# A change to a kernel

A Trainium2 kernel in raw Bass. Each change is traced through the code before it is run; then its result is given, and at the end why.

## The inputs

From the reference program:

~~~python
kernel_name = 'mk_gnn_resnorm_d4_gnn_r16_a76f2f'
~~~

The reference program's inputs, by name, type and shape:

~~~text
x: float32 [6250, 256]
src: int32 [100000]
dst: int32 [100000]
edge_attr_128: float32 [100000, 128]
edge_weight: float32 [100000]
L0_gnn_W: float32 [256, 256]
L0_gnn_b: float32 [256]
L1_gnn_W1: float32 [256, 256]
L1_gnn_b1: float32 [256]
L1_gnn_W2: float32 [256, 256]
L1_gnn_b2: float32 [256]
L1_gnn_eps: float32 []
L1_gnn_gamma: float32 [256]
L1_gnn_beta: float32 [256]
L2_gnn_eps: float32 [1]
L2_gnn_W1: float32 [256, 256]
L2_gnn_b1: float32 [256]
L2_gnn_g1: float32 [256]
L2_gnn_be1: float32 [256]
L2_gnn_W2: float32 [256, 256]
L2_gnn_b2: float32 [256]
L2_gnn_g2: float32 [256]
L2_gnn_be2: float32 [256]
L3_gnn_w_W: float32 [256, 256]
L3_gnn_w_b: float32 [256]
L3_gnn_ew_W: float32 [128, 256]
L3_gnn_ew_b: float32 [256]
L3_gnn_a_W: float32 [768, 1]
L3_gnn_a_b: float32 [1]
~~~

## The kernel

This version passes the check below. Parts that the changes do not touch are left out, as marked.

~~~python
from contextlib import ExitStack
import concourse.bass as bass
from concourse import mybir
P = 128
ALU = mybir.AluOpType
ACT = mybir.ActivationFunctionType
F32 = mybir.dt.float32
I32 = mybir.dt.int32
BF16 = mybir.dt.bfloat16
F32R = mybir.dt.float32r
U8 = mybir.dt.uint8
AX_X = mybir.AxisListType.X
N_NODES = 6250
N_EDGES = 100000
D = 256
D_EDGE = 128
KC = D // P
T = -(-N_NODES // P)
LAST = N_NODES - (T - 1) * P
NPAD = T * P
COLS = 784
EP = N_EDGES // COLS
TAIL = N_EDGES - EP * COLS
EVEN = EP // 16 * 16
SLOPE = 0.2
LN_EPS = 1e-5
BN_EPS = 1e-5
G = 8
RG = 4
R = G * RG
BIN = 16
FULL = BIN * P
SLOTS = T * BIN
SUMS = SLOTS + T
GROUPS = SLOTS // G
ROUNDS = (T - 1) // 2
PADS = T * FULL - N_EDGES
MOST_SLOTS = (N_EDGES + T * (P - 1)) // P
ITERS = -(-MOST_SLOTS // R)
SLOTS3 = ITERS * R
GROUPS3 = SLOTS3 // G
RG3 = 5
R3 = G * RG3
HALF = G // 2
FRONT = P
LIST = FRONT + T * FULL + P
SPARE = P * COLS - N_EDGES
NO_EDGE = -100000.0
PAD_STEP = 9
assert PAD_STEP * (5 * P - 1) < N_NODES
UC = 7
CH = SLOTS // UC
CB = T // UC
RS = 3
WS = 2 * D
RINGS = (RS, RS, RG, RG3)
assert PADS >= 0 and CH <= P and CH % BIN == 0 and GROUPS % RG == 2 and 2 * G == BIN and R == 2 * BIN
assert N_EDGES // P + T <= SLOTS3 and (N_EDGES + T * P) // P <= SLOTS3 <= UC * P
SC = 7
SG = 4
DITERS = COLS // (SC * SG)
EC = 4
RN = 32
SITERS = -(-COLS // RN)
ES = RN // EC
AR = 4
MARKED = 31
MARKED_END = 40
RANKED = T + 1
RSTEPS = 4
RC = 8
RB = RN // RC
NO_NODE = 8191
# ... lines 74 to 80 stand in the diff
JOB_LAG = 3
JOBS_INSIDE = ITERS - JOB_LAG
assert RG3 > JOB_LAG and ITERS % RG3 == 1 and ITERS > 2 * RG3
assert T % 2 and all((2 * j + 3) * BIN + 2 * j + 2 <= R * (j + JOB_LAG) for j in range(JOBS_INSIDE))
assert JOBS_INSIDE == ROUNDS - 1 == NJ - 2
assert EP == P - 1 and 0 < TAIL < COLS and TAIL % EC == 0 and SB * (NB - 1) + 1 == T and NB % 2 and DITERS * SC * SG == COLS
assert COLS % RN == RN // 2 and ES % 2 == 0 and ES % AR == 0 and RB % 2 == 0
assert NJ == SITERS
RING_TILE = T - R3
OWN_FIRST_BATCH = RING_TILE // SB
def wait(eng, sem, n):
    if not isinstance(n, int) or n > 0:
        eng.wait_ge(sem, n)
def rounds(eng, n, body, first=True):
    if first:
        body(0)
    with eng.Fori(1 if first else 0, n) as i:
        body(i)
def batches(eng, body):
    body(0, 0, SB)
    body(1, 1, SB)
    with eng.Fori(1, (NB - 1) // 2) as i:
        for q in range(2):
            body(i * 2 + q, q, SB)
    body(NB - 1, 0, 1)
def staggered(eng, ahead, behind):
    def body(b, q, nt):
        ahead(b, q, nt)
        if not isinstance(b, int) or b > 0:
            behind(b - 1, 1 - q, SB)
    batches(eng, body)
    behind(NB - 1, 0, 1)
def in_job(j):
    return 1 if isinstance(j, int) and j == NJ - 1 else 2
def places(j):
    n = in_job(j)
    return slice(2 * j, 2 * j + n) if isinstance(j, int) else bass.ds(j * 2, n)
def all_jobs(eng, body):
    body(0)
    with eng.Fori(1, NJ - 1) as j:
        body(j)
    body(NJ - 1)
def all_rounds(eng, body):
    for r in range(-1, ROUNDS):
        body(r)
def quarters(r):
    return range(2, RG) if isinstance(r, int) and r < 0 else range(RG)
def group_of(r, k):
    return r * RG + (k + 2)
def bin_of(r, k):
    return r * 2 + (1 + k // 2)
def sums_until(layer, r, k):
    return r * (2 * BIN + 2) + (layer * SUMS + (BIN + 1) * (1 + k // 2) + (k % 2) * (G + 1))
def all_rounds_3(eng, body):
    for i in range(ITERS):
        body(i, i // RG3, i % RG3)
def ring_uses(layer, n):
    return sum(len(range(n, GROUPS, RINGS[i])) for i in range(layer) if n < RINGS[i])
def ring_place(layer, g):
    return (g + 1) % RS if layer < 2 else g % RG
def ring_group_3(b, u, k):
    return b, u * RG + k
def edge_rounds(eng, edge_round):
    for i in range(SITERS):
        edge_round(i)
def last_round(i):
    return isinstance(i, int) and i == SITERS - 1
def steps_in(i):
    return ES // 2 if last_round(i) else ES
def ranks_in(i):
    return RB // 2 if last_round(i) else RB
def attr_loads(n):
    return 1 if n * EC < TAIL else 2
def attr_landed(n):
    return 16 * sum(attr_loads(m) for m in range(n % AR, n + 1, AR))
def batch(body, b):
    if 0 <= b < NB:
        body(b, b % 2, min(SB, T - b * SB))
def own_batch(n):
    return (n + OWN_FIRST_BATCH) % NB
def each_batch(body, first=0, end=NB):
    for b in range(first, end):
        body(b, b % 2, min(SB, T - b * SB))
def gnn_program(nc, a, out):
    with ExitStack() as ctx:
        def sb(name, shape, dt=F32):
            return ctx.enter_context(nc.sbuf_tensor(name, shape, dt))
        table = [nc.dram_tensor(f"table{i}", [NPAD, w], F32).ap() for i, w in enumerate((WS, WS, D, HW))]
        rec_src = nc.dram_tensor("rec_src", [LIST + SPARE, 4], F32).ap()
        rec_dst = nc.dram_tensor("rec_dst", [LIST + SPARE, 2], F32).ap()
        def two_names(name, shape):
            with nc.sbuf_tensor(name, shape, F32) as whole:
                pass
            return whole, sb(name + "_parts", shape, F32R)
        X = sb("X", [P, T, D])
        ACC = sb("ACC", [P, T * D])
        ZT, ZT_parts = two_names("ZT", [P, T * HW])
        meta_src = sb("meta_src", [P, SLOTS, 4])
        meta_dst = sb("meta_dst", [P, SLOTS3, 2])
        tile_src = sb("tile_src", [P, SUMS + 1], I32)
        tile_dst = sb("tile_dst", [P, SUMS + 1], I32)
        reset = sb("reset", [P, SLOTS3])
        cslot = sb("cslot", [P, SLOTS3])
        sel_x, sel_x_parts = two_names("sel_x", [P, P])
        unit_at = sb("unit_at", [P, 2 * (UC + 1) + UC], I32)
        unit_tile = sb("unit_tile", [P, UC])
# ... lines 187 to 195 stand in the diff
        before = sb("before", [P, P])
        bias16 = sb("bias16", [P, 2, D], BF16)
        ones16 = sb("ones16", [P, P], BF16)
        col = sb("col", [P, 24])
        ends = sb("ends", [P, 3, 3, T])
        small = sb("small", [P, 6, T])
        s1 = sb("s1", [P, T])
        lin = sb("lin", [P, KC + 1])
        zsum = sb("zsum", [P, 2, 2, EC])
        endT = sb("endT", [P, 3, 4])
        tile_at = sb("tile_at", [P, 2, T], I32)
        next_key = sb("next_key", [P, 1], I32)
        unordered = sb("unordered", [P, 2])
        seen = sb("seen", [P, 1], I32)
        token = sb("token", [P, 1])
        lane_no = sb("lane_no", [P, 1])
        att = sb("att", [P, 5, G])
        runmax = sb("runmax", [P, 2, 1 + G])
        corr = sb("corr", [P, 2, G])
        rsum = sb("rsum", [P, 2, G])
        ev = sb("ev", [P, G])
        bias = sb("bias", [P, 2, G])
        mv = sb("mv", [P, KC, 8])
        acc3 = ACC[:, :].rearrange("p (t w) -> p t w", w=D)
        accd = acc3[:, :, 0:D]
        ht = ZT[:, :].rearrange("p (t w) -> p t w", w=HW)
        o = T * HW - R * HW
        ring = ZT[:, o:].rearrange("p (s w) -> p s w", w=HW)
        o = T * HW - RS * G * WS
        assert o >= 0
        ring_parts = ZT_parts[:, o:].rearrange("p (s w) -> p s w", w=WS)
        o += G * WS
        split_last = [ZT[:, o + q * 2 * WS:o + (q + 1) * 2 * WS].rearrange("p (i w) -> p i w", w=WS) for q in range(2)]
        o = T * HW - R3 * HW
        ring_3 = ZT[:, o:].rearrange("p (s w) -> p s w", w=HW)
        o = 0
        logit = ZT[:, o:o + G * P].rearrange("p (s e) -> p s e", e=P)
        o += G * P
        probT = ZT[:, o:o + G * P].rearrange("p (s e) -> p s e", e=P)
        assert o + G * P <= T * HW - R3 * HW
        sel = xT[:, :, :, :].rearrange("p q k n -> p q (k n)")[:, :, 0:G * P].rearrange("p b (s e) -> p b s e", e=P)
        sel_parts = xT_parts[:, :, :, :].rearrange("p q k n -> p q (k n)")[:, :, 0:G * P].rearrange("p b (s e) -> p b s e", e=P)
        other_out = z1[:, :].rearrange("p (q j d) -> p q j d", q=1, j=SB)
        other = z1[:, 0:G * P].rearrange("p (s e) -> p s e", e=P)
        rows_ = ZT[:, 0:15 * COLS].rearrange("p (r c) -> p r c", c=COLS)
        key = [rows_[:, 0].bitcast(I32), rows_[:, 1].bitcast(I32)]
        bucket, pos = rows_[:, 2], rows_[:, 3]
        run = [rows_[:, 4], rows_[:, 5]]
        weight_row = rows_[:, 6]
        rec_of = [rows_[:, 7].bitcast(I32), rows_[:, 8].bitcast(I32)]
        ibuf = rec_of[1]
        o = 3 * COLS
        steps = ZT[:, o:o + RANKED * RB * (RC + 1)].rearrange("p (s t c) -> p s t c", s=RB, t=RANKED)
        o += RANKED * RB * (RC + 1)
        found_rows = ZT[:, o:o + RC]
        assert o + RC <= 6 * COLS
        pay_src = ZT[:, 9 * COLS:13 * COLS].rearrange("p (c f) -> p c f", f=4)
        pay_dst = ZT[:, 13 * COLS:15 * COLS].rearrange("p (c f) -> p c f", f=2)
        pay = [pay_src, pay_dst]
        mask = ACC[:, 0:RANKED * COLS // 4].bitcast(U8).rearrange("p (b c) -> p b c", b=RANKED)
        o = RANKED * COLS // 4
        attr = ACC[:, o:o + AR * EC * D_EDGE].rearrange("p (b c d) -> p b c d", b=AR, d=D_EDGE)
        assert o + AR * EC * D_EDGE <= T * D
        sidx = z1[:, 0:SG * SC].bitcast(I32).rearrange("p (k c) -> p k c", k=SG)
        spay = z1[:, SG * SC:3 * SG * SC].rearrange("p (k c f) -> p k c f", k=SG, f=2)
        o = 15 * COLS
        below = ZT[:, o:o + 2 * SITERS + 2]
        o += 2 * SITERS + 2
        below_out = ZT[:, o:o + COLS // 2].bitcast(BF16)
        assert o + COLS // 2 <= T * HW and 2 * SITERS > T
        slot_no = reset
        later, giving, of_bin, of_place = [cslot[0:T, i * 64:i * 64 + T] for i in range(4)]
        row_key, row_units = ends[:, 0, 0, :], ends[:, 0, 1, :]
        row_starts, row_whole, row_flag = [ends[:, 1, j, :] for j in range(3)]
        row_filled, row_need, row_line = [ends[:, 2, j, :] for j in range(3)]
        row_from = small[:, 3, :]
        rank_base = small[:, 3:5, :].rearrange("p i t -> p (i t)")[:, 0:RANKED]
        one_hot = cslot[0:T, 0:SLOTS]
        one_hot_3 = cslot[0:T, :]
        cols = att[:, :, :].rearrange("p i g -> p (i g)")
# ... lines 276 to 278 left out
        job_xT = [None, z1[:, 0:2 * D], bc[:, 0:2, :].rearrange("p v d -> p (v d)")]
        job_z = z1[:, 2 * D:4 * D]
# ... lines 281 to 283 left out
        assert (UC + 1) * P * 4 <= T * HW - (RS - 1) * G * WS
# ... lines 285 to 288 left out
        rows_3.append(z1[:, 0:4 * P].rearrange("p (e f) -> p e f", f=4))
# ... lines 290 to 296 left out
        term = z1[:, 0:D].bitcast(BF16).rearrange("p (i d) -> p i d", i=2)
        left = z1[:, D:3 * D].rearrange("p (i d) -> p i d", i=2)
        split_rows = flat_dst[:, 400:400 + 2 * WS].rearrange("p (i w) -> p i w", w=WS)
        attrT = xT[:, :, :, :].rearrange("p q k n -> p (q k) n")
        first_xT = z1[:, 0:2 * D].rearrange("p (k n) -> p k n", k=KC)
# ... lines 302 to 304 left out
        table_at = [flat_dst[:, 400:400 + SUMS], z1[:, 128:128 + SUMS]]
# ... lines 306 to 384 left out
        def tiles(view, b, nt):
            return view[:, b * SB:b * SB + nt] if isinstance(b, int) else view[:, bass.ds(b * SB, nt)]
        def zt(b, k, n):
            if isinstance(b, int):
                o = b * SB * HW + k * min(SB, T - b * SB) * P
                return ZT[:, o:o + n]
            return ZT[:, bass.ds(b * (SB * HW) + k * (SB * P), n)]
# ... lines 392 to 394 left out
        def own_tiles(eng, which, at, most=T - 1):
            _, found = nc.values_load_multi_w_load_instructions(
                tile_at[0:1, which, at], engines=(eng,), min_val=0, max_val=most,
                skip_runtime_bounds_check_because="a place holds one of T tiles")
# ... lines 399 to 416 left out
        def _(sp):
# ... lines 418 to 429 left out
            sp.dma_start(ewW[:, :], a["L3_gnn_ew_W"]).then_inc(sem["weights_in"], 16)
# ... lines 431 to 519 left out
            def store_h(b, q, nt):
                found = own_tiles(mybir.EngineType.SP, 0, nodes_of(b, nt))
                wait(sp, sem["h_step"], b + 1)
                for j, t in enumerate(found):
                    at = b * SB + j
                    one = slice(at, at + 1) if isinstance(at, int) else bass.ds(at, 1)
                    sp.dma_start(table[3][bass.ds(t * P, P), :],
                                 ht[:, one, :].rearrange("p o w -> p (o w)")).then_inc(sem["table_in"], 16)
# ... lines 528 to 539 left out
        def _(pool):
# ... lines 541 to 637 left out
            def gather(layer):
                width = HW if layer == 3 else D
# ... lines 640 to 684 left out
        def _(act):
# ... lines 686 to 900 left out
            def bn_relu_0(b, q, nt):
                rows = tiles(acc3, b, nt).rearrange("p t d -> p (t d)")
# ... lines 903 to 937 left out
            def relu_rows(b, q, nt):
                wait(act, sem["y_psum"], b + (YB[3] + 1))
                nc.scalar.activation(tiles(ht, b, nt)[:, :, 0:D], node_rows_psum(nt), ACT.Relu,
# ... lines 941 to 1020 left out
        def _(pe):
# ... lines 1022 to 1104 left out
            for m in range(KC):
                mm = nc.tensor.transpose(ps[:, 6, m * P:(m + 1) * P], ewW[:, m * P:(m + 1) * P], ident[:, :])
# ... lines 1107 to 1123 left out
            def edge_z(i, u):
# ... lines 1125 to 1127 left out
                for j in range(EC):
                    o = ps[:, 2 + 2 * q + j // 2, (j % 2) * D:(j % 2 + 1) * D]
                    nc.tensor.matmul(o, ones16[:, :], bias16[:, 1, :], start=True, stop=False)
                    mm = nc.tensor.matmul(o, attrT[:, u % 4, j * P:(j + 1) * P], ewW[:, :], start=False, stop=True)
# ... lines 1132 to 1355 left out
        def _(dve):
# ... lines 1357 to 1706 left out
            def registers(tiles, at, n):
                _, found = nc.values_load_multi_w_load_instructions(
                    tiles[0:1, bass.ds(at, n)], engines=(mybir.EngineType.DVE,), min_val=0,
                    max_val=(T - 1) * D, skip_runtime_bounds_check_because="a slot's tile is one of T")
                return found
            def tile_sums(tiles, i, k):
                return registers(tiles, i * R + k * G, G)
# ... lines 1714 to 1841 left out
            dve.wait_ge(sem["eps_ready"], 1)
            aggregate_all(0, {0: rows_0, 1: scales_0, 3: parts_0})
            rows_0(NJ - 2)
            scales_0(NJ - 2)
            rows_0(NJ - 1)
            scales_0(NJ - 1)
            parts_0(NJ - 2)
            parts_0(NJ - 1)
            take_list(1)
            dve.wait_ge(sem["weights_in"], WEIGHTS[1])
            link(v.memset(bias16[:, 0, :], 0.0))
            link(v.tensor_copy(b2_term, bc[:, 0, :]))
            link(v.tensor_copy(bias16[0:1, 0, :], b2_term[0:1, :]))
            link(v.tensor_tensor(b2_left, bc[:, 0, :], b2_term, ALU.subtract))
            link(v.tensor_copy(b2_term, b2_left))
            link(v.tensor_copy(bias16[32:33, 0, :], b2_term[32:33, :]))
            link(v.tensor_tensor(b2_left, b2_left, b2_term, ALU.subtract))
            v.tensor_copy(bias16[64:65, 0, :], b2_left[64:65, :]).then_inc(sem["bias_split"], 1)
            dve.wait_ge(sem["acc_zeroed"], NJ)
            aggregate_all(1, {0: first_quarter_1, 1: second_quarter_1, 3: sums_1})
            y, z = NJ - 2, NJ - 1
            add_own(1, 1)(y)
            add_own(1, 1)(z)
            rows_1(y - 1)
            scales_1(y - 1)
            sums_1(y)
            rows_1(y)
            sums_1(z)
            scales_1(y)
            rows_1(z)
            scales_1(z)
            dve.wait_ge(sem["acc_zeroed"], 2 * NJ)
            aggregate_all(2, {0: add_own(2, 0), 3: column_stats})
            add_own(2, 0)(NJ - 2)
            add_own(2, 0)(NJ - 1)
            column_stats(NJ - 2)
            column_stats(NJ - 1)
            for which, (g, be) in enumerate(((G1, BE1), (G2, BE2))):
                def gather_stats(b, q, nt):
                    wait(dve, sem["z_sbuf"], b * 2 + 2 * (ZB["2b"] + 1))
                    n = nt * P if not isinstance(b, int) else min(nt * P, N_NODES - b * SB * P)
                    for m in range(KC):
                        v.bn_stats(stats[1][:, m, bass.ds(b, 1), :].rearrange("p o s -> p (o s)"),
                                   zt(b, m, n)).then_inc(sem["bn_in"], 1)
                if which == 1:
                    take_list_3()
                    batches(dve, gather_stats)
                    slot_tiles_3()
                dve.wait_ge(sem["bn_in"], (NJ + which * NB) * KC)
                for m in range(KC):
                    link(v.bn_aggr(mv[:, m, 0:2], stats[which][:, m, :, :].rearrange("p b s -> p (b s)")))
                v.tensor_scalar(mv[:, :, 2], mv[:, :, 1], BN_EPS, None, ALU.add).then_inc(sem["bn_var"], 1)
                dve.wait_ge(sem["bn_sqrt"], which + 1)
                link(v.reciprocal(mv[:, :, 4], mv[:, :, 3]))
                link(v.tensor_tensor(mv[:, :, 5], mv[:, :, 4], col[:, g:g + 2], ALU.mult))
                link(v.tensor_tensor(mv[:, :, 7], mv[:, :, 0], mv[:, :, 5], ALU.mult))
                v.tensor_tensor(mv[:, :, 6], col[:, be:be + 2], mv[:, :, 7], ALU.subtract).then_inc(sem["bn_scale"], 1)
                dve.wait_ge(sem["bn_scale"], which + 1)
            back_step, back_last = norm_steps("ln_step2", 2), norm_steps("ln_step3", 1)
            def back(b, q, nt):
                rows = x_rows(own_tiles(mybir.EngineType.DVE, 0, nodes_of(b, nt)))
                wait(dve, sem["back_psum"], b + 1)
                for j, x in enumerate(rows):
                    ins = v.tensor_tensor(tile_of(acc3, b, j), ps[:, 2 * q + j // 2, (j % 2) * D:(j % 2 + 1) * D], x, ALU.add)
                ins.then_inc(sem["back_used"], 1)
                wait(dve, sem["back_used"], b + 1)
                row_stats(3, back_step, b, norms(3)[:, q], [tile_of(acc3, b, j) for j in range(nt)])
            def rows_2(b, q, nt):
                one_over(3, back_last, b, norms(3)[:, q], nt, b + (ROWS[2] - 1))
            h_step = norm_steps("h_step", 1)
            def products(b, nt, out, vector, total):
                for j in range(nt):
                    t = b * SB + j
                    ins = v.scalar_tensor_tensor(out[:, j, :], tile_of(ht[:, :, 0:D], b, j), 1.0, bc[:, vector, :],
                                                 ALU.mult, ALU.mult, accum_out=total[:, t:t + 1])
                return ins
            other_total = ZT[:, D:T * HW:HW]
            def leaky_rows(b, q, nt):
                if b == 0:
                    dve.wait_ge(sem["weights_in"], WEIGHTS[3])
                dve.wait_ge(sem["y_psum"], b + (YB[3] + 1))
                h = tiles(ht, b, nt)[:, :, 0:D]
                dve.wait_ge(sem["h_relu"], b + 1)
                v.scalar_tensor_tensor(h, node_rows_psum(nt), SLOPE, h, ALU.mult, ALU.add).then_inc(sem["y_used"], 1)
            def other_products(b, q, nt):
                dve.wait_ge(sem["y_used"], b + (YB[3] + 1))
                h_step(b, products(b, nt, other_out[:, 0], 2, other_total))
            def own_products(n):
                b = own_batch(n)
                h_step(NB + n, products(b, min(SB, T - b * SB), own_out, 1, s1))
            for t in range(NB + 2):
                batch(back, t)
                batch(leaky_rows, t - 2)
                batch(rows_2, t)
                batch(other_products, t - 2)
            for n in range(NB):
                own_products(n)
            v.tensor_scalar(s1[:, :], s1[:, :], col[:, AB:AB + 1], None, ALU.add).then_inc(sem["s1_ready"], 1)
            link(v.tensor_scalar(cslot[0:T, :], slot_no[0:T, :], endT[0:T, 0, 1:2], None, ALU.is_ge))
            link(v.tensor_scalar(reset[0:T, :], slot_no[0:T, :], endT[0:T, 0, 0:1], None, ALU.is_ge))
            link(v.tensor_tensor(reset[0:T, :], reset[0:T, :], cslot[0:T, :], ALU.subtract))
            dve.wait_ge(sem["c_psum"], 1)
            v.tensor_copy(before[0:T, :], ps[0:T, 6, 0:P]).then_inc(sem["c_ready"], 1)
            h = SLOTS3 // 2
            for j in range(2):
                dve.wait_ge(sem["c_psum"], 2 + j)
                v.tensor_copy(cslot[:, j * h:(j + 1) * h], ps[:, 4 + j, 0:h]).then_inc(sem["c_ready"], 1)
            dve.wait_ge(sem["tile_ready"], 3)
            link(v.memset(reset[:, 0:1], -BIG))
            link(v.tensor_tensor(reset[:, 1:], tile_src[:, 1:SLOTS3], tile_src[:, 0:SLOTS3 - 1], ALU.not_equal))
            link(v.tensor_scalar(reset[:, 1:], reset[:, 1:], -BIG, None, ALU.mult))
            link(v.memset(wsum[:, :], 0.0))
            v.memset(runmax[:, :, :], FLOOR).then_inc(sem["c_ready"], 1)
            dve.wait_ge(sem["c_ready"], 4)
            dve.wait_ge(sem["table_in"], TABLE_IN[3])
            def edge_values(i, k, b, e):
                g = i * RG + k
                dve.wait_ge(*ring_filled_3(b, e))
                slots = bass.ds(i * R + k * G, G)
                wait(dve, sem["mask_part"], g * G)
                v.tensor_tensor(ev[:, :], ring_3[:, ring_slots_3(e), D], value_3[:, slots],
                                ALU.add).then_inc(sem["ev_ready"], 1)
                for j in range(G):
                    lane = meta_dst[:, bass.ds(i * R + (k * G + j), 1), 1:2].rearrange("p o f -> p (o f)")
                    v.tensor_scalar(other[:, j, :], iota[:, :], lane, None, ALU.not_equal).then_inc(sem["ne_ready"], 1)
            MAX_STEPS = 4
            def maxima(i, k, s):
                g, q = i * RG + k, k % 2
                slots = bass.ds(i * R + k * G, G)
                now = runmax[:, q, 1:1 + G]
                if s > 0:
                    wait(dve, sem["max_ready"], g * MAX_STEPS + s)
                if s == 0:
                    wait(dve, sem["t_psum"], g + 1)
                    v.tensor_copy(runmax[:, q, 0:1], runmax[:, 1 - q, G:G + 1])
                    v.tensor_reduce(att[:, 1, :], att_bank(q).rearrange("p (s e) -> p s e", e=P), AX_X,
                                    ALU.max).then_inc(sem["max_ready"], 1)
                elif s == 1:
                    v.scalar_tensor_tensor(att[:, 2, :], att[:, 1, :], FLOOR, cslot[:, slots], ALU.max,
                                           ALU.add).then_inc(sem["max_ready"], 1)
                elif s == 2:
                    v.tensor_tensor_scan(now, reset[:, slots], att[:, 2, :], runmax[:, q, 0:1], ALU.add,
                                         ALU.max).then_inc(sem["max_ready"], 1)
                elif s == 3:
                    v.tensor_tensor(bias[:, q, :], cslot[:, slots], now, ALU.subtract)
                    v.tensor_tensor(att[:, 3, :], runmax[:, q, 0:G], reset[:, slots], ALU.add).then_inc(sem["max_ready"], 1)
                elif s == 4:
                    wait(dve, sem["corr_ready"], g)
                    v.tensor_tensor(att[:, 4, :], att[:, 3, :], now, ALU.subtract).then_inc(sem["bias_ready"], 1)
            def after(i, k, n):
                return (i, k + n) if k + n < RG else (i + 1, k + n - RG)
            def attend(i, k, b, u, last):
                g, q = i * RG + k, k % 2
                into = tile_sums(tile_src, i, k)
                dve.wait_ge(sem["corr_ready"], g + 1)
                for j in range(G):
                    n = i * R + (3 * SUMS + k * G + j)
                    dst = Xf[:, bass.ds(into[j], D)]
                    if j % 2 == 0:
                        wait(dve, sem["summed"], slot_done(n, j))
                    wait(dve, sem["added"], n)
                    v.scalar_tensor_tensor(dst, dst, corr[:, q, j:j + 1], slot_sum(j), ALU.mult,
                                           ALU.add).then_inc(sem["added"], 1)
                    if 2 <= j <= MAX_STEPS + 2 and (not last or k + 2 < RG):
                        maxima(*after(i, k, 2), j - 2)
                    if j == 3 and (not last or k + 3 < RG):
# ... lines 2008 to 2082 left out
~~~

## The check

Each version is built for the chip and then run in the instruction-level simulator with its race detector on. The run must end, and the outputs must be finite and agree with the reference within bounds. A version can fail by a data race, a semaphore race, a deadlock, NaN or inf, wrong values, a read of memory that it has not written, or a refusal by the build. The simulator fills memory that was never written with NaN and refuses most reads of bytes that still belong to an earlier tile.

## Change 1, to the kernel above

~~~diff
--- before.py
+++ after.py
@@ -74,7 +74,7 @@
 FAR = 4096
 BIG = 1e30
 FLOOR = -1e20
-HW = D + 1
+HW = D + 8
 SB = 4
 NB = -(-T // SB)
 NJ = -(-T // 2)
@@ -187,9 +187,9 @@
         donor = sb("donor", [P, 2, 52], U8)
         W = sb("W", [P, 2 * KC, D])
         bc = sb("bc", [P, 3, D])
-        ewW = sb("ewW", [P, D])
         xT, xT_parts = two_names("xT", [P, 2, KC, SB * P])
         z1 = sb("z1", [P, SB * D])
+        ewW = z1[:, 3 * D:4 * D]
         ident = sb("ident", [P, P])
         iota = sb("iota", [P, P])
         ones = sb("ones", [P, P])
~~~

### Trace

1. The diff, hunk by hunk.
   - Hunk 1: `HW = D + 8` takes the width from 257 to 264. It touches `ZT`, `table[3]`, `ht`, `ring`, `ring_parts`, `split_last`, `ring_3`, `zt`, `other_total` and the layer 3 gather width.
   - Hunk 2: `ewW` loses its own [128, 256] tensor and becomes `z1[:, 768:1024]`.

2. Space. T = 49, so `ZT` holds 12936 floats, 51744 B (+1372). `ewW` gives back 1024 B, net +348.
   - ITERS = 26 and SLOTS3 = 832.
   - X and ACC 100352, ZT 51744, meta 12544 + 6656, tile lists 6672, reset and cslot 6656, sel_x 512, units 120, donor 104, W 4096, bc 3072, xT 8192, z1 4096.
   - ident, iota and ones 1536, before 512, bias16 1024, ones16 256, the small tensors 4292. Total 212436 B.
   - The Trainium skill's SBUF page leaves about 208 KiB, 212992 B. Rounding every odd tensor up to 32 bytes adds 364, giving 212800. The printed allocations fit.

3. Do the asserts hold?
   - RS·G·WS = 12288 leaves o = 648, which is ≥ 0.
   - The `logit` and `probT` pair ends at 2048, against 9·264 = 2376.
   - `(UC + 1) * P * 4` = 4096, against 12936 − 8192 = 4744.
   - `below_out` ends at 12204, inside 12936. All hold.

4. Do the rings meet new neighbours?
   - `ring_parts` places were 305, 4401, 8497; now 648, 4744, 8840. Layer 2 groups were 4369, 6425, 8481, 10537; now 4488, 6600, 8712, 10824.
   - Group 0 met places 0 and 1, and still does (4488 < 4744). Group 1 stays in place 1. Group 2 met places 1 and 2, and still does (8712 < 8840). Group 3 stays in place 2.
   - `ring_3` starts at tile 9 in both versions, so `RING_TILE` is unchanged. `logit` and `probT` still touch tiles 0 to 7. None of these dependencies changes its pair.

5. Transposed layout and statistics. `zt` puts batch b at 1056·b with 1024 floats, inside the batch. The last batch starts at 12672 and ends at 12928. `ZT[:, D:T*HW:HW]` yields 256, 520, ..., 12928, which is 49 columns and matches `ring_3[..., D]`.

6. `store_h` copies all 264 columns of `ht`. Who writes columns 257 to 263? For tile 0 (257..263), tile 1 and tile 2 of a batch, `zt` data lies there. Tile 3 has 1049..1055, outside `zt`, and tile 48 has 12929..12935. Both lie in `ring_parts`, 648..12936, whose slots are 512 wide for `WS`-wide tables. The gather bodies are not printed, but the slot shape indicates full rows. The stored values are never used: only 0:D and column D are meaningful. The source is therefore previously written storage.

7. Operand forms. The store's 1056-byte rows match `[NPAD, HW]`. `ewW[:, :]` on a slice of `z1` is an ordinary unit-step operand with all 128 partitions, legal for DMA, transpose and matmul. `z1` is defined one line before the view.

8. Does anything overwrite `ewW` while PE needs it? It is loaded with `weights_in`, read by the transposes into bank 6, and read in each `edge_z` for rounds 0 to 24. Views of `z1` on 768..1023:
   - `first_xT` 0..511, `term` 0..255, `left` 256..767, `sidx`/`spay` 0..83 and the `rows_3` entry 0..511 all stop before 768.
   - `job_z` covers 512..1023. Its companion `job_xT` has None for layer 0, where `first_xT` serves, so this points to layers 1 and 2, after the edge rounds.
   - `table_at[1]` covers 128..960 and does overlap. It concerns slot lists, which likely follow the edge rounds.
   - `other` belongs to layers 2 and 3, `other_out` to layer 3.

9. Could those later writes race with the last `edge_z` matmul? List work likely follows consumption of that PSUM, and layer 1 work follows layer 0. The exact waits are in omitted parts. The printed `edge_z` is the only repeated reader of `ewW`, and layer 3 takes its values from `value_3` rather than `ewW`.

10. Could the initial load collide with an earlier user of `z1`? The load stands at the start of the SP block, and the printed early views stay below 768. Some views are left out, so this remains the weaker point.

11. Weighing: no printed line gives a failure. The riskiest access is `ewW` in `z1[:, 768:1024]` during the edge rounds; `left = z1[:, D:3*D]`, ending at 768, and the None in `job_xT` are the lines that keep it clear. The new padding columns are backed by `ring_parts`. The forecast is a pass, with residual doubt about a hidden `z1` user.

Verdict before the run: it passes the check (chance of passing: 73 in 100).

### Result

The version read memory that it had not written, or went out of bounds.

~~~text
RuntimeError: Attempt to read data for sbuf tensor ZT (id: 8) accessed memory that's potentially conflicting with
  - ZT_parts (line 167, 
~~~

## Trying a fix

The message, cut after "line 167,", says that a read through `ZT` (id 8) meets bytes held by its other name, `ZT_parts`. Line 167 belongs to the message's `ZT_parts` entry. With `HW = D + 8`, `store_h` reads columns 0..263 of each `ht` tile. The relu and leaky steps write 0..255, and `other_total` writes 256. Nothing printed writes 257..263 afterwards. `zt` covers 1056·b to 1056·b + 1023, so 1049..1055 for b = 0 and 12929..12935 are missed. `ring_parts` starts at 648 and likely wrote both last, in earlier gathers. The `HW` line set this off: at 257 no such column existed. A repair must write columns `D + 1:HW` through `ZT` before each store. A shorter store would leave table columns unwritten for the wider gather; `other_products` already precedes `h_step`.

~~~diff
--- before.py
+++ after.py
@@ -1926,4 +1926,5 @@
             def other_products(b, q, nt):
                 dve.wait_ge(sem["y_used"], b + (YB[3] + 1))
+                v.memset(tiles(ht, b, nt)[:, :, D + 1:HW], 0.0)
                 h_step(b, products(b, nt, other_out[:, 0], 2, other_total))
             def own_products(n):
~~~

The memset writes the seven spare columns through `ZT` before the products whose `h_step` releases the store. It follows `y_psum` for the same batch, so it is ordered like the existing column `D` write and stays inside that batch's 1056 floats. No semaphore count or allocation changes. The remaining risk is a left-out reader of the spare columns, or a left-out user of `z1[:, 768:1024]` while `ewW` is live, which the first message could have hidden. Chance of passing: 77 in 100.

The patched version passed the check.

The run confirms that writing columns `D + 1:HW` through `ZT` before `h_step` removes the refused read. It does not show which earlier write held the bytes, a guess at left-out gathers; the patched version was not run on a chip. The patch only quiets the check: as far as the printed code shows, the padding columns are never used, so the results are the same with or without the memset. "A repair must write columns `D + 1:HW`" is too strong: storing and gathering only columns `0:D + 1` would also keep the padding from being read (not run; the gather is left out). "`zt` covers 1056·b to 1056·b + 1023" fails for the last batch: `min(SB, T - b * SB)` gives 12672..12927.

## Why change 1 failed

The rule comes from the check: most reads of bytes that still belong to another tensor are refused, and `two_names` makes two tensors of one storage. At `D + 1` the writes to `0:D` and to column D through `ZT` filled the whole row. On a chip the stale padding would only travel to `table[3]` and back; only the checker objects, as far as the printed code shows (not run).

The trace in hindsight. Step 6 went wrong. It asked "Who writes columns 257 to 263?", placed the padding inside `ring_parts`, and closed with "The source is therefore previously written storage." That treated any earlier write as sufficient, though `two_names` gives the storage two owners. Its remark that the values are never used bears on harm, not on whether the checker permits the read.

Step 11 repeated the error by counting "backed by `ring_parts`" as protection. It also ranked `ewW` in `z1` as the riskiest access; the patched version keeps that placement and passes. The byte sum of step 2 and the ring places of step 4 recount correctly.

To carry over. When a row is widened by padding and a DMA copies whole rows, see that the last write of each padding column before the copy goes through the tensor name that the copy reads, or leave the padding out of the copy. A write through an alias such as `ZT_parts` does not satisfy this check, even if the value is never used.
